# A change to a kernel

A Trainium2 kernel in raw Bass. Each change is traced through the code before it is run; then its result is given, and at the end why.

## The inputs

The reference program's inputs, by name, type and shape:

~~~text
x: float32 [128, 32, 256]
itok_B_1_198: int32 [128]
itok_Bx257_0_4111: int32 [128, 257]
itok_B_37_3939: int32 [128]
L0_cond_weights: float32 [200, 32, 32]
L1_cond_Wq: float32 [256, 256]
L1_cond_Wk: float32 [128, 256]
L1_cond_Wv: float32 [128, 256]
L1_cond_Wo: float32 [256, 256]
L1_cond_q_norm_scale: float32 [32]
L1_cond_k_norm_scale: float32 [32]
L1_cond_k_blocks: float32 [4112, 4, 16, 32]
L1_cond_v_blocks: float32 [4112, 4, 16, 32]
~~~

## The kernel

This version passes the check below. Parts that the changes do not touch are left out, as marked.

~~~python
import numpy as np
import concourse.bass as bass
from concourse import mybir
from contextlib import ExitStack
F32 = mybir.dt.float32
I32 = mybir.dt.int32
ALU = mybir.AluOpType
ACT = mybir.ActivationFunctionType
AX = mybir.AxisListType
P = 128
B, T, D = 128, 32, 256
H, G, HD = 8, 4, 32
H2 = H // G
HALF = HD // 2
BLOCK, WINDOW = 16, 128
NBLK = 257
# ... lines 17 to 21 left out
BW = G * BLOCK * HD
TOK = G * HD
TPS = P // T
NT = B // TPS
NG = NT // 2
SLOTS = 11
PADDED = 16
BACK = WINDOW // BLOCK
WR = 3
# ... lines 31 to 36 stand in the diff
TWO_PI_A, TWO_PI_B = 6.28125, 0.0019350051879882812
TWO_PI_C = float(2 * np.pi - TWO_PI_A - TWO_PI_B)
ROUND = float(1.5 * 2 ** 23)
PI_IN = 3.1415925
def constants():
# ... lines 42 to 44 left out
    row = lambda a: np.tile(np.asarray(a, np.float64).reshape(1, -1), (P, 1))
    parts = {
# ... lines 47 to 55 left out
        "eps": np.full((P, 1), EPS),
        "slot": row(np.arange(SLOTS)),
# ... lines 58 to 67 stand in the diff
        at[name] = (n, a.shape[1])
        n += a.shape[1]
    return np.concatenate([a.astype(np.float32) for a in parts.values()], axis=1), at
def build(nc, at, x, cond, table, kv_lens, l0_w, wq, wk, wv, wo, q_scale, k_scale, k_blocks, v_blocks, consts, out):
    with ExitStack() as ctx:
        def sb(name, cols, dt=F32):
            return ctx.enter_context(nc.sbuf_tensor(name, [P, cols], dt))
        def sem(name):
            return ctx.enter_context(nc.semaphore(name))
        l0_rows = nc.dram_tensor("l0_rows", (B, T * HD), F32, kind="Internal").ap()
        new_kv = nc.dram_tensor("new_kv", (B * T, 2 * TOK), F32, kind="Internal").ap()
        upd = [nc.dram_tensor(n, (NW, BW), F32, kind="Internal").ap() for n in ("updated_k", "updated_v")]
        X = sb("x_res", NT * D)
        Q = sb("q_rows", NT * D)
        CST = sb("consts", consts.shape[1])
        WO_T = sb("wo_t", H2 * D)
        WQ_T = sb("wq_t", 2 * D)[:, :]
        RSTD_Q = sb("rstd_q", NT * H)
        ROWS = sb("rows", 512)[:, :]
        small = sb("small", 520)
        ints = sb("ints", 120, I32)
        ARENA = sb("arena", 31744)
        def c(name, a=0, b=None):
            s, n = at[name]
            return CST[:, s + a:s + (n if b is None else b)]
        x3 = X[:, :].rearrange("p (j d) -> p j d", d=D)
        q3 = Q[:, :].rearrange("p (j d) -> p j d", d=D)
        used = [0]
        def cut(n):
            s = used[0]
            used[0] += n
            return small[:, s:s + n]
        kv_f, a_f, r_f = cut(1), cut(1), cut(1)
        slot_no, blk = cut(SLOTS), cut(PADDED)
        by_tile = cut(2 * NT)
        pos, hi, lo = cut(NT), cut(NT), cut(NT)
# ... lines 104 to 111 stand in the diff
            n_cols[0] += n
            return ints[:, s:s + n]
        kv_i, a_i, cond_i = icut(1), icut(1), icut(1)
        base_idx, win_idx = icut(WR), icut(WR * BLOCK)
        idx_cache, idx_upd = icut(NG), icut(NG)
# ... lines 117 to 132 stand in the diff
        A1 = R0 + 8192
        L0_W = region(A1, NT * HD).rearrange("p (j d) -> p j d", d=HD)
        W_DIAG = [region(A1 + 1024 + P * i, P) for i in range(8)]
        W_DIAG4 = [region(A1 + 1024 + 512 * i, 512).rearrange("p (j s d) -> p j s d", j=4, s=TPS) for i in range(2)]
# ... lines 137 to 172 stand in the diff
        cand_set, win_set, base_set, lhs_set, idx_ps, idx_set = (sem(n) for n in (
            "cand_set", "win_set", "base_set", "lhs_set", "idx_ps", "idx_set"))
        turned, kept_w, angles, sines, cosines, gains, tables_q, tables_k = (sem(n) for n in (
            "turned", "kept_w", "angles", "sines", "cosines", "gains", "tables_q", "tables_k"))
        l0_w_set, w_diag_set, l0_done, x1s_set, x1_kept, x1_turned, x1t_set, kv_done, kv_kept = (sem(n) for n in (
            "l0_w_set", "w_diag_set", "l0_done", "x1s_set", "x1_kept", "x1_turned", "x1t_set", "kv_done", "kv_kept"))
        k_squared, k_crossed, k_summed, k_added, k_root, k_roped, kv_stored = (sem(n) for n in (
            "k_squared", "k_crossed", "k_summed", "k_added", "k_root", "k_roped", "kv_stored"))
        xq_set, xq_turned, xqt_set, q_done, q_kept = (sem(n) for n in (
# ... lines 182 to 189 stand in the diff
        v_in = [sem(f"v_in{i}") for i in range(2)]
        kt_set, vt_set, q_scaled, qd_set, mask_set = (sem(n) for n in (
            "kt_set", "vt_set", "q_scaled", "qd_set", "mask_set"))
        scored, masked, probs, p_turned, p_kept, v_turned, v_kept = (sem(n) for n in (
# ... lines 194 to 197 left out
        KC, KN = 4, NT // 4
        QC, QN = 8, NT // 8
        def table_parts(cos_tab, sin_tab, g0):
            sin, cos = (a.rearrange("p (j f) -> p j f", f=HALF) for a in (ANG[1], ANG[2]))
            return [(tab[:, :, HALF * half:HALF * (half + 1)], trig,
# ... lines 203 to 208 stand in the diff
            sp.dma_start(kv_i, kv_lens.rearrange("(b o) -> b o", o=1)).then_inc(ints_in, 16)
            sp.dma_start(TBL_I, table).then_inc(ints_in, 16)
            sp.dma_start(CST[:, :], consts).then_inc(consts_in, 16)
# ... lines 212 to 239 stand in the diff
                    sp.wait_ge(y_set, 2 * g + b2 + 1)
                    sp.dma_start(out_tiles[bass.ds(2 * g + b2, 1)].rearrange("o p t -> p (o t)"),
                                 Y[b2]).then_inc(y_sent[b2], 16)
# ... lines 243 to 245 left out
        def _(pool):
            steps = [0]
            def link(ins):
                steps[0] += 1
                ins.then_inc(pool_step, 1)
                pool.wait_ge(pool_step, steps[0])
            pool.dma_start(cond_i, cond.rearrange("(b o) -> b o", o=1)).then_inc(cond_in, 16)
            pool.wait_ge(cond_in, 16)
            pool.indirect_dma_start(Q[:, 0:T * HD], None, l0_w.rearrange("s c d -> s (c d)"),
                                    bass.IndirectOffsetOnAxis(cond_i, 0), bounds_check=CONDS - 1,
# ... lines 256 to 263 stand in the diff
                wide = [P, 4, TPS, HD]
                pool.tensor_tensor(W_DIAG4[q % 2], L0_W[:, 4 * q:4 * q + 4, :].unsqueeze(2).to_broadcast(wide),
                                   c("same_quadrant").rearrange("p (s d) -> p s d", s=TPS).unsqueeze(1).to_broadcast(wide),
                                   ALU.mult).then_inc(w_diag_set, 1)
# ... lines 268 to 333 stand in the diff
                    pool.wait_ge(qd_set, n - 1)
                pool.tensor_tensor(QS[n % 2].rearrange("p (h d) -> p h d", d=HD),
# ... lines 336 to 346 left out
        def _(dve):
            steps = [0]
            def link(ins):
                steps[0] += 1
                ins.then_inc(dve_step, 1)
                dve.wait_ge(dve_step, steps[0])
# ... lines 353 to 362 left out
            link(dve.tensor_scalar(slot_no, c("slot"), a_f, -float(BACK), ALU.add, ALU.add))
            link(dve.tensor_scalar(slot_no, slot_no, 0.0, float(NBLK - 1), ALU.max, ALU.min))
            link(dve.memset(blk, SKIP))
            for s in range(SLOTS):
                dve.scalar_tensor_tensor(MATCHES[:, NBLK * s:NBLK * (s + 1)], c("column"), slot_no[:, s:s + 1], TBL,
                                         ALU.is_equal, ALU.mult, accum_out=blk[:, s:s + 1]).then_inc(dve_step, 1)
# ... lines 369 to 375 stand in the diff
            dve.wait_ge(spread_ps, 1)
            link(dve.tensor_scalar(pos, PS[6][:, 0:NT], c("t"), None, ALU.add))
# ... lines 378 to 398 left out
            dve.tensor_scalar(a2, a2, -2.0, 1.0, ALU.mult, ALU.add).then_inc(cosines, 1)
            dve.wait_ge(cosines, 1)
            for part in table_parts(COS_K, SIN_K, 2 * HD):
# ... lines 402 to 428 stand in the diff
            steps[0] += SLOTS
            dve.wait_ge(dve_step, steps[0])
# ... lines 431 to 435 left out
            place = c("seq_of_slot").unsqueeze(2).to_broadcast([P, 8, PADDED])
            link(dve.tensor_tensor(lhs[0], blk.unsqueeze(1).to_broadcast([P, 8, PADDED]), place, ALU.mult))
# ... lines 438 to 464 stand in the diff
                qt = q3[:, tiles, :].rearrange("p j (h d) -> p j h d", d=HD)
                ta, tb = (a.rearrange("p (j h d) -> p j h d", j=QN, h=H) for a in (TA, TB))
                wide = [P, QN, H, HD]
                dve.wait_ge(q_squared, n + 1)
                dve.tensor_reduce(ss, SQ.rearrange("p (h d) -> p h d", d=HD), AX.X, ALU.add).then_inc(q_summed, 1)
                dve.tensor_tensor(ta, qt, COS_Q[:, tiles, :].unsqueeze(2).to_broadcast(wide), ALU.mult).then_inc(dve_step, 1)
                for half in range(2):
                    dve.tensor_tensor(tb[:, :, :, HALF * half:HALF * (half + 1)],
                                      qt[:, :, :, HALF * (1 - half):HALF * (2 - half)],
                                      SIN_Q[:, tiles, HALF * half:HALF * (half + 1)].unsqueeze(2).to_broadcast([P, QN, H, HALF]),
                                      ALU.mult).then_inc(dve_step, 1)
                dve.wait_ge(dve_step, base + 4 * n + 3)
                dve.tensor_tensor(qt, ta, tb, ALU.add).then_inc(dve_step, 1)
                dve.wait_ge(q_root, n + 1)
# ... lines 479 to 501 stand in the diff
                dve.wait_ge(got[p], 16 * (g - p) + 32)
                cols = slice(BW // 2 * half, BW // 2 * (half + 1))
                dve.transpose(turned[p][:, cols].rearrange("p (g k o) -> p g o k", g=G // 2, o=BLOCK),
                              buf[p][:, cols].rearrange("p (g o d) -> p g o d", g=G // 2, d=HD)).then_inc(done, 1)
            unit = dve.alloc_register("units_scored")
            dve.reg_mov(unit, 0)
            def spread_q(n, b2):
                dve.wait_ge(q_scaled, n + 1)
                for rg in range(TPS):
                    ins = dve.transpose(QD[b2][T * rg:T * (rg + 1), :, T * rg:T * (rg + 1)],
                                        QS[b2][T * rg:T * (rg + 1), :].rearrange("p (h d) -> p h d", d=HD))
                ins.then_inc(qd_set, 1)
            def mask_lower(n):
                dve.tensor_scalar(LOWER, c("neg_dist"), lo[:, bass.ds(n, 1)], 0.0, ALU.add, ALU.max).then_inc(mask_set, 1)
            def mask(n, b2):
                dve.wait_ge(mask_set, 2 * n + 1)
                dve.scalar_tensor_tensor(MASK[b2], c("dist"), hi[:, bass.ds(n, 1)], LOWER, ALU.subtract, ALU.max).then_inc(mask_set, 1)
# ... lines 519 to 525 stand in the diff
                    dve.tensor_tensor_reduce(out=PR[b2][:, h, :], in0=PS[S_BANK[b2][g]][:, KEYS * h2:KEYS * (h2 + 1)],
                                             in1=MASK[b2], scale=1.0, scalar=HUGE, op0=ALU.add, op1=ALU.min,
                                             accum_out=NMAX[b2][:, h:h + 1]).then_inc(masked, 1)
# ... lines 529 to 545 left out
            def stage(n, m, i):
# ... lines 547 to 572 left out
                    scale_o(n - 2, b2)
                if new:
# ... lines 575 to 587 stand in the diff
                for m in range(4):
                    stage(4 * i + m, m, i)
# ... lines 590 to 592 left out
        def _(act):
# ... lines 594 to 616 left out
            def tiles8(k):
                for u in range(8):
                    j, slot = 8 * k + u, u % 2
                    static = isinstance(k, int)
                    turned_x1(j, slot)
                    if not static or j + 1 < NT:
                        stage_x1(j + 1, 1 - slot)
                        keep_x1(j + 1, 1 - slot)
                    if not static or j:
                        keep_kv(j - 1, 1 - slot)
            stage_x1(0, 0)
            keep_x1(0, 0)
            tiles8(0)
            with act.Fori(1, NT // 8 - 1) as k:
# ... lines 631 to 638 stand in the diff
            def keep_q(j, slot):
                act.wait_ge(q_done, j + 1)
                act.activation(Q[:, bass.ds(D * j, D)], PS[4 + slot][:, 0:D], ACT.Copy).then_inc(q_kept, 1)
            def root_q(n):
# ... lines 643 to 681 stand in the diff
                    act.wait_ge(masked, 8 * n + h + 1)
                    act.activation(PR[b2][:, h, :], PR[b2][:, h, :], ACT.Exp, bias=NMAX[b2][:, h:h + 1], scale=-1.0,
                                   accum_out=SUMS[b2][:, h:h + 1]).then_inc(probs, 1)
# ... lines 685 to 715 left out
        def _(pe):
# ... lines 717 to 723 left out
            for e in range(H2):
                for o in range(2):
                    ins = pe.transpose(PS[2][:, D * e + P * o:D * e + P * (o + 1)],
                                       W_RAW[:, 4 + o, P * e:P * (e + 1)], ident)
            ins.then_inc(turned, 1)
            pe.wait_ge(spread_rhs, 2)
            pe.matmul(PS[6][:, 0:2 * NT], c("token_of_seq"), by_tile, start=True, stop=True).then_inc(spread_ps, 1)
# ... lines 731 to 739 stand in the diff
                    pe.wait_ge(x1s_set, j + 1)
                    for half in range(2):
                        ins = pe.transpose(PS[2 + slot][:, P * half:P * (half + 1)], X1S[slot][:, P * half:P * (half + 1)], ident)
# ... lines 743 to 759 stand in the diff
            ins.then_inc(idx_ps, 1)
# ... lines 761 to 778 stand in the diff
                ago = S_AGO[b2][g]
                if not isinstance(n, int) or 4 * n + g >= ago:
                    pe.wait_ge(masked, 8 * n + 2 * (g - ago + 1))
                for h2 in range(H2):
                    ins = pe.matmul(PS[S_BANK[b2][g]][:, KEYS * h2:KEYS * (h2 + 1)], QD[b2][:, H2 * g + h2, :],
# ... lines 784 to 867 left out
    ins = {
        "x": x, "cond": itok_B_1_198, "table": itok_Bx257_0_4111, "kv_lens": itok_B_37_3939, "l0_w": L0_cond_weights,
        "wq": L1_cond_Wq, "wk": L1_cond_Wk, "wv": L1_cond_Wv, "wo": L1_cond_Wo,
        "q_scale": L1_cond_q_norm_scale, "k_scale": L1_cond_k_norm_scale,
        "k_blocks": L1_cond_k_blocks, "v_blocks": L1_cond_v_blocks, "consts": table,
    }
# ... lines 874 to 879 left out
~~~

## The check

Each version is built for the chip and then run in the instruction-level simulator with its race detector on. The run must end, and the outputs must be finite and agree with the reference within bounds. A version can fail by a data race, a semaphore race, a deadlock, NaN or inf, wrong values, a read of memory that it has not written, or a refusal by the build. The simulator fills memory that was never written with NaN and refuses most reads of bytes that still belong to an earlier tile. The race detector takes semaphore waits and drains, with what follows from them, as order. Queue order serves between TensorE's matmuls and transposes, except in the row-tile case below; on another engine it does not order a compute instruction's write after an earlier compute instruction's read, whatever the distance. It also counts as data races, when nothing orders them, two engines on one PSUM bank and 32-partition quadrant, reads included; two matmuls from different row tiles of one tiling mode into one bank and quadrant; and two Pool instructions in which different Q7 cores both read or both write the same 16 partitions, the cores being counted from each operand's start partition. A wait on an engine's compute instruction covers its earlier compute instructions. Most reads of SBUF or PSUM bytes last written under another tensor's name are refused, padding included.

## Change 1, to the kernel above

~~~diff
--- before.py
+++ after.py
@@ -31,6 +31,8 @@
 KEYS = SLOTS * BLOCK
 CH = KEYS // 2
 NW = WR * B
+SPREAD = (0, 2, 1)
+ORDER = (2, 0, 1)
 SKIP = 65536.0
 BIG = float(2.0 ** 100)
 HUGE = 3.0e38
@@ -58,10 +60,10 @@
         "column": row(np.arange(NBLK)),
         "inv_freq": row(1.0 / np.float32(THETA) ** (np.arange(HALF, dtype=np.float32) / np.float32(HALF))),
         "off": row(np.arange(BLOCK)),
-        "first_token": row(T * np.arange(B) + 1),
+        "first_code": row(T * np.arange(B) + BLOCK + 1),
         "dist": row(dist * BIG),
         "neg_dist": row(-dist * BIG),
-        "writer": row(np.arange(NW) + 1),
+        "writer": row([B * j + b + 1 for j in SPREAD for b in range(B)]),
     }
     at, n = {}, 0
     for name, a in parts.items():
@@ -104,8 +106,8 @@
         qk_gain = cut(4 * HD)
         match, miss = cut(SLOTS), cut(SLOTS)
         ss, sd = cut(HD), cut(HD)
-        won = small[:, 460:508]
-        assert used[0] <= 460
+        won, won_whole = cut(WR * BLOCK), cut(WR)
+        assert used[0] <= 520
         n_cols = [0]
         def icut(n):
             s = n_cols[0]
@@ -117,16 +119,10 @@
         def region(s, n):
             return ARENA[:, s:s + n]
         BASE = [[region(4096 * j + 2048 * kv, BW) for kv in range(2)] for j in range(WR)]
-        W_RAW = region(0, 1536).rearrange("p (o d) -> p o d", d=D)
-        TBL_I = ARENA[:, 1536:1536 + NBLK].bitcast(I32)
-        TBL = region(1536 + NBLK, NBLK)
-        ANG = [region(2050 + 512 * i, NT * HALF) for i in range(3)]
-        EQ = region(3586, WR * NW)
-        JUNK = region(4738, NW)
-        DIAG = region(5122, 512)
-        CAND = region(5634, WR * BLOCK * B).rearrange("p (o j b) -> p o j b", j=WR, b=B)
-        MATCHES = region(5634, SLOTS * NW)
-        LHS = [region(5634 + 4224 + P * i, P) for i in range(2)]
+        W_RAW = region(8192, 1536).rearrange("p (o d) -> p o d", d=D)
+        TBL_I = ARENA[:, 9728:9728 + NBLK].bitcast(I32)
+        TBL = region(9728 + NBLK, NBLK)
+        ANG = [region(10242 + 512 * i, NT * HALF) for i in range(3)]
         R0 = 12288
         MERGE = [region(R0 + 4096 * j, BLOCK * 2 * TOK) for j in range(WR)]
         ROW = region(R0, NT * 2 * TOK).rearrange("p (j c) -> p j c", c=2 * TOK)
@@ -137,36 +133,46 @@
         W_KV = region(A1 + 2048, 2 * D).rearrange("p (c n) -> p c n", c=2)
         X1S = [region(A1 + 2560 + D * i, D) for i in range(2)]
         X1T = [region(A1 + 3072 + D * i, D) for i in range(2)]
-        SS_K, SD_K = region(A1 + 3584, NT * G), region(A1 + 3584 + NT * G, NT * G)
         SQ, TA, TB = (region(24576 + 1024 * i, 1024) for i in range(3))
+        DIAG = SQ[:, 0:512]
+        JUNK = [region(25600 + 2 * B * i, 2 * B) for i in range(8)]
         TABS = [region(27648 + 1024 * i, NT * HD).rearrange("p (j d) -> p j d", d=HD) for i in range(4)]
         COS_Q, SIN_Q, COS_K, SIN_K = TABS
-        XQS = [region(29696 + D * i, D) for i in range(2)]
-        XQT = [region(30208 + D * i, D) for i in range(2)]
-        KG = [region(2048 * i, BW) for i in range(2)]
-        VG = [region(4096 + 2048 * i, BW) for i in range(2)]
-        KT = [region(8192 + 2048 * i, BW) for i in range(2)]
-        VT = [region(12288 + 2048 * i, BW) for i in range(2)]
-        PR = [region(16384 + H * KEYS * i, H * KEYS).rearrange("p (h k) -> p h k", k=KEYS) for i in range(2)]
-        PT = [region(19200 + 2048 * i, 2048) for i in range(2)]
-        VR = [region(23296 + 1024 * i, 1024) for i in range(2)]
-        QD = [region(25344 + 1024 * i, 1024).rearrange("p (h n) -> p h n", n=P) for i in range(2)]
-        AT = [region(27392 + D * i, D) for i in range(2)]
-        RB = region(27904, D)
-        Y = [region(28160 + D * i, D) for i in range(2)]
-        R32 = [region(28672 + D * i, D) for i in range(2)]
-        QS = [region(29184 + D * i, D) for i in range(2)]
-        MASK = [region(29696 + KEYS * i, KEYS) for i in range(2)]
-        LOWER = region(30048, KEYS)
-        NMAX = [region(30224 + H * i, H) for i in range(2)]
-        SUMS = [region(30240 + H * i, H) for i in range(2)]
+        SS_K, SD_K = RSTD_Q[:, 0:NT * G], RSTD_Q[:, NT * G:2 * NT * G]
+        def spare(at_, n):
+            return Q[:, T * HD + at_:T * HD + at_ + n]
+        MATCHES = spare(0, SLOTS * NW)
+        CAND = spare(0, BLOCK * 2 * B).rearrange("p (o j b) -> p o j b", j=2, b=B)
+        COVERS = spare(4224, BLOCK * B).rearrange("p (o b) -> p o b", b=B)
+        EQ = spare(4224, WR * NW)
+        LHS = [spare(4224 + WR * NW + P * i, P) for i in range(2)]
+        CODE = spare(4224 + 2048, WR * B)
+        XQS = sb("xq_now", D)[:, :]
+        XQT = [sb(f"xq_turned{i}", D)[:, :] for i in range(2)]
+        KG = [region(24576, BW), region(28672, BW)]
+        VG = [region(26624, BW), region(0, BW)]
+        KT = [region(12288, BW), region(2048, BW)]
+        VT = [region(14336, BW), region(4096, BW)]
+        PR = [region(6144 + H * KEYS * i, H * KEYS).rearrange("p (h k) -> p h k", k=KEYS) for i in range(2)]
+        QD = [region(8960 + 1024 * i, 1024).rearrange("p (h n) -> p h n", n=P) for i in range(2)]
+        AT = [region(11008 + D * i, D) for i in range(2)]
+        R32 = [region(11520 + D * i, D) for i in range(2)]
+        RB = region(12032, D)
+        PT = [region(16384 + 2048 * i, 2048) for i in range(2)]
+        VR = [region(20480 + 1024 * i, 1024) for i in range(2)]
+        Y = [region(22528 + D * i, D) for i in range(2)]
+        QS = [region(23040 + D * i, D) for i in range(2)]
+        MASK = [region(23552 + KEYS * i, KEYS) for i in range(2)]
+        LOWER = region(23904, KEYS)
+        NMAX = [region(24080 + H * i, H) for i in range(2)]
+        SUMS = [region(24096 + H * i, H) for i in range(2)]
         PS = [ctx.enter_context(nc.psum_tensor(f"bank{i}", [P, 512], F32)) for i in range(8)]
         S_BANK = ((0, 1, 2, 0), (1, 2, 0, 1))
         S_AGO = ((2, 2, 5, 3), (3, 3, 3, 3))
         O_PS, R_PS, Y_PS = PS[6][:, 0:D], PS[7][:, 0:D], PS[7][:, D:2 * D]
         consts_in, ints_in, w_in, gain_in, l0_got, l0_kept, l0_in = (sem(n) for n in (
             "consts_in", "ints_in", "w_in", "gain_in", "l0_got", "l0_kept", "l0_in"))
-        x_in, cond_in = sem("x_in"), sem("cond_in")
+        x_first_in, x_in, cond_in = sem("x_first_in"), sem("x_in"), sem("cond_in")
         dve_step, pool_step, act_step = sem("dve_step"), sem("pool_step"), sem("act_step")
         spread_rhs, spread_ps, diag_set, rows_ps, rows_set = (sem(n) for n in (
             "spread_rhs", "spread_ps", "diag_set", "rows_ps", "rows_set"))
@@ -182,8 +188,9 @@
             "xq_set", "xq_turned", "xqt_set", "q_done", "q_kept"))
         base_in = [sem(f"base_in{j}") for j in range(WR)]
         won_in = [sem(f"won_in{j}") for j in range(WR)]
-        laid_k, laid_v, merged_k, merged_v, upd_stored = (sem(n) for n in (
-            "laid_k", "laid_v", "merged_k", "merged_v", "upd_stored"))
+        laid_k, laid_v, laid_v2, merged_k, merged_v = (sem(n) for n in (
+            "laid_k", "laid_v", "laid_v2", "merged_k", "merged_v"))
+        upd_stored = [sem(f"upd_stored{j}") for j in range(WR)]
         q_squared, q_summed, q_root, q_rstd = (sem(n) for n in ("q_squared", "q_summed", "q_root", "q_rstd"))
         cleared = sem("cleared")
         k_in = [sem(f"k_in{i}") for i in range(2)]
@@ -203,6 +210,14 @@
                      qk_gain[:, g0 + g:g0 + g + HALF].unsqueeze(1).to_broadcast([P, NT, HALF]))
                     for tab, half, trig, g in ((cos_tab, 0, cos, 0), (cos_tab, 1, cos, HALF),
                                                (sin_tab, 0, sin, HD + HALF), (sin_tab, 1, sin, 0))]
+        def lay(copy, merge, base, kv, done, *more):
+            copy(merge.rearrange("p (o c) -> p o c", o=BLOCK)[:, :, TOK * kv:TOK * (kv + 1)]
+                 .rearrange("p o (g d) -> p g o d", g=G),
+                 base[kv].rearrange("p (g o d) -> p g o d", g=G, o=BLOCK), *more).then_inc(done, 1)
+        def lay_back(copy, base, merge, kv, done, *more):
+            copy(base[kv].rearrange("p (g o d) -> p g o d", g=G, o=BLOCK),
+                 merge.rearrange("p (o c) -> p o c", o=BLOCK)[:, :, TOK * kv:TOK * (kv + 1)]
+                 .rearrange("p o (g d) -> p g o d", g=G), *more).then_inc(done, 1)
         block = ctx.enter_context(nc.Block())
         @block.sync
         def _(sp):
@@ -212,28 +227,29 @@
             sp.dma_start(W_RAW[:, 0:2, :], wq.rearrange("(o p) d -> p o d", p=P)).then_inc(w_in, 16)
             sp.dma_start(W_RAW[:, 2, :], wk).then_inc(w_in, 16)
             sp.dma_start(W_RAW[:, 3, :], wv).then_inc(w_in, 16)
+            sp.wait_ge(l0_got, 16)
+            sp.dma_start(l0_rows, Q[:, 0:T * HD]).then_inc(l0_kept, 16)
+            sp.dma_start(qk_gain[:, 0:HD], q_scale.rearrange("(o d) -> o d", o=1).to_broadcast([P, HD])).then_inc(gain_in, 16)
+            sp.dma_start(qk_gain[:, 2 * HD:3 * HD], k_scale.rearrange("(o d) -> o d", o=1).to_broadcast([P, HD])).then_inc(gain_in, 16)
             for o in range(2):
                 for e in range(H2):
                     sp.dma_start(W_RAW[:, 4 + o, P * e:P * (e + 1)].rearrange("p (g d) -> p g d", d=HD),
                                  wo[P * o:P * (o + 1), :].rearrange("p (g e d) -> p e g d", e=H2, d=HD)[:, e]).then_inc(w_in, 16)
-            sp.dma_start(qk_gain[:, 0:HD], q_scale.rearrange("(o d) -> o d", o=1).to_broadcast([P, HD])).then_inc(gain_in, 16)
-            sp.dma_start(qk_gain[:, 2 * HD:3 * HD], k_scale.rearrange("(o d) -> o d", o=1).to_broadcast([P, HD])).then_inc(gain_in, 16)
-            sp.wait_ge(l0_got, 16)
-            sp.dma_start(l0_rows, Q[:, 0:T * HD]).then_inc(l0_kept, 16)
             x_tiles = x.rearrange("(j s) c t -> (s c) j t", s=TPS)
-            for n in range(2):
-                sp.dma_start(x3[:, 16 * n:16 * n + 16, :], x_tiles[:, 16 * n:16 * n + 16, :]).then_inc(x_in, 16)
-            sp.wait_ge(l0_kept, 16)
-            sp.dma_start(L0_W, l0_rows.rearrange("(j s) (c d) -> (s c) j d", s=TPS, d=HD)).then_inc(l0_in, 16)
+            for n in range(4):
+                if n == 1:
+                    sp.wait_ge(l0_kept, 16)
+                    sp.dma_start(L0_W, l0_rows.rearrange("(j s) (c d) -> (s c) j d", s=TPS, d=HD)).then_inc(l0_in, 16)
+                sp.dma_start(x3[:, 8 * n:8 * n + 8, :], x_tiles[:, 8 * n:8 * n + 8, :]).then_inc(x_in if n else x_first_in, 16)
             for n in range(KC):
                 sp.wait_ge(k_roped, n + 1)
                 sp.dma_start(new_kv.rearrange("(j p) c -> p j c", p=P)[:, KN * n:KN * (n + 1), :],
                              ROW[:, KN * n:KN * (n + 1), :]).then_inc(kv_stored, 16)
-            for j in range(WR):
-                sp.wait_ge(merged_k, j + 1)
-                sp.dma_start(upd[0][P * j:P * (j + 1), :], BASE[j][0]).then_inc(upd_stored, 16)
-                sp.wait_ge(merged_v, j + 1)
-                sp.dma_start(upd[1][P * j:P * (j + 1), :], BASE[j][1]).then_inc(upd_stored, 16)
+            for i, j in enumerate(ORDER):
+                sp.wait_ge(merged_k, i + 1)
+                sp.dma_start(upd[0][P * j:P * (j + 1), :], BASE[j][0]).then_inc(upd_stored[j], 16)
+                sp.wait_ge(merged_v, i + 1)
+                sp.dma_start(upd[1][P * j:P * (j + 1), :], BASE[j][1]).then_inc(upd_stored[j], 16)
             out_tiles = out.rearrange("(j s) c t -> j (s c) t", s=TPS)
             with sp.Fori(0, NG) as g:
                 for b2 in range(2):
@@ -256,8 +272,10 @@
                                     oob_is_err=False).then_inc(l0_got, 16)
             pool.wait_ge(l0_in, 16)
             pool.wait_ge(consts_in, 16)
-            pool.tensor_tensor(L0_W, L0_W, c("eye_t").unsqueeze(1).to_broadcast([P, NT, HD]), ALU.add).then_inc(l0_w_set, 1)
-            pool.wait_ge(l0_w_set, 1)
+            def add_eye(n):
+                pool.tensor_tensor(L0_W[:, 8 * n:8 * n + 8, :], L0_W[:, 8 * n:8 * n + 8, :],
+                                   c("eye_t").unsqueeze(1).to_broadcast([P, 8, HD]), ALU.add).then_inc(l0_w_set, 1)
+                pool.wait_ge(l0_w_set, n + 1)
             def w_diag(q):
                 if q >= 2:
                     pool.wait_ge(l0_done, 4 * (q - 1))
@@ -268,66 +286,78 @@
             def table_q(n):
                 pool.tensor_tensor(*table_parts(COS_Q, SIN_Q, 0)[n], ALU.mult).then_inc(tables_q, 1)
             def key_squares(n):
-                tiles = slice(KN * n, KN * (n + 1))
-                k = ROW[:, tiles, 0:TOK]
+                k = ROW[:, KN * n:KN * (n + 1), 0:TOK]
                 pool.wait_ge(kv_kept, KN * (n + 1))
                 if n:
                     pool.wait_ge(k_summed, n)
                 pool.tensor_tensor(SQ.rearrange("p (j c) -> p j c", c=TOK), k, k, ALU.mult).then_inc(k_squared, 1)
-                if n:
-                    pool.wait_ge(k_added, n)
-                k4 = k.rearrange("p j (g d) -> p j g d", d=HD)
-                tb = TB.rearrange("p (j g d) -> p j g d", g=G, d=HD)
-                for half in range(2):
-                    pool.tensor_tensor(tb[:, :, :, HALF * half:HALF * (half + 1)],
-                                       k4[:, :, :, HALF * (1 - half):HALF * (2 - half)],
-                                       SIN_K[:, tiles, HALF * half:HALF * (half + 1)].unsqueeze(2)
-                                       .to_broadcast([P, KN, G, HALF]), ALU.mult).then_inc(k_crossed, 1)
-            for q in range(8):
-                w_diag(q)
-                if q == 1:
-                    pool.wait_ge(cosines, 1)
-                    pool.wait_ge(gains, 1)
-                if q in (2, 3, 4, 5):
-                    table_q(q - 2)
-                if q == 5:
-                    pool.wait_ge(tables_k, 4)
-                    key_squares(0)
-            for n in range(1, KC):
-                key_squares(n)
-            pool.wait_ge(win_set, 1)
-            pool.wait_ge(base_set, 1)
-            pool.wait_ge(idx_set, 2)
-            for j in range(WR):
+            def get_base(j):
                 for kv, cache in enumerate((k_blocks, v_blocks)):
                     pool.indirect_dma_start(BASE[j][kv], None, cache.rearrange("n g o d -> n (g o d)"),
                                             bass.IndirectOffsetOnAxis(base_idx[:, j:j + 1], 0),
                                             bounds_check=CACHE - 1, oob_is_err=False).then_inc(base_in[j], 16)
+            for q in range(8):
+                if q % 2 == 0:
+                    add_eye(q // 2)
+                w_diag(q)
+                if q == 1:
+                    pool.wait_ge(base_set, 1)
+                    get_base(0)
+                    get_base(1)
+                    pool.wait_ge(cosines, 1)
+                    pool.wait_ge(gains, 1)
+                if q in (2, 3):
+                    table_q(2 * q - 4)
+                    table_q(2 * q - 3)
+                if q == 4:
+                    pool.wait_ge(kept_w, 5)
+                    pool.wait_ge(tables_k, 4)
+                    pool.wait_ge(tables_q, 4)
+                    get_base(2)
+                if q == 5:
+                    key_squares(0)
+            for n in range(1, KC - 1):
+                key_squares(n)
+            pool.wait_ge(base_in[2], 32)
+            pool.wait_ge(kv_done, NT)
+            lay(pool.tensor_copy, MERGE[2], BASE[2], 1, laid_v2)
+            pool.wait_ge(win_set, 1)
             pool.wait_ge(kv_stored, 16 * KC)
-            for j in range(WR):
-                pool.wait_ge(laid_k, j + 1)
-                pool.wait_ge(laid_v, j + 1)
+            for i, j in enumerate(ORDER):
+                pool.wait_ge(laid_k, i + 1)
+                if i:
+                    pool.wait_ge(laid_v, i)
+                else:
+                    pool.wait_ge(laid_v2, 1)
                 for o in range(BLOCK):
                     pool.indirect_dma_start(MERGE[j][:, 2 * TOK * o:2 * TOK * (o + 1)], None, new_kv,
                                             bass.IndirectOffsetOnAxis(win_idx[:, BLOCK * j + o:BLOCK * j + o + 1], 0),
                                             bounds_check=B * T - 1, oob_is_err=False).then_inc(won_in[j], 16)
-            pool.wait_ge(upd_stored, 16 * 2 * WR)
-            for i in range(2):
-                pool.memset(KG[i], 0.0).then_inc(cleared, 1)
-                pool.memset(VG[i], 0.0).then_inc(cleared, 1)
-            pool.wait_ge(cleared, 4)
-            def gather(g, buf, got, cache, new):
+            def gather_cache(g, buf, got, cache):
                 pool.indirect_dma_start(buf[g % 2], None, cache.rearrange("n g o d -> n (g o d)"),
                                         bass.IndirectOffsetOnAxis(idx_cache[:, g:g + 1], 0),
                                         bounds_check=CACHE - 1, oob_is_err=False).then_inc(got[g % 2], 16)
+            def gather_new(g, buf, got, new):
                 pool.wait_ge(got[g % 2], 32 * (g // 2) + 16)
                 pool.indirect_dma_start(buf[g % 2], None, new,
                                         bass.IndirectOffsetOnAxis(idx_upd[:, g:g + 1], 0),
                                         bounds_check=NW - 1, oob_is_err=False).then_inc(got[g % 2], 16)
+            def gather(g, buf, got, cache, new):
+                gather_cache(g, buf, got, cache)
+                gather_new(g, buf, got, new)
             keys, values = (KG, k_in, k_blocks, upd[0]), (VG, v_in, v_blocks, upd[1])
+            pool.wait_ge(idx_set, 2)
+            pool.wait_ge(cleared, 3)
+            gather_cache(0, *keys[:3])
+            gather_cache(0, *values[:3])
+            gather_cache(1, *keys[:3])
+            pool.wait_ge(cleared, 4)
+            gather_cache(1, *values[:3])
+            for j in range(WR):
+                pool.wait_ge(upd_stored[j], 32)
             for g in range(2):
-                gather(g, *keys)
-                gather(g, *values)
+                for what in (keys, values):
+                    gather_new(g, what[0], what[1], what[3])
             pool.wait_ge(q_rstd, QC)
             for n in range(NT):
                 if n >= 2:
@@ -369,7 +399,7 @@
             steps[0] += SLOTS
             dve.wait_ge(dve_step, steps[0])
             for j in range(WR):
-                dve.tensor_scalar(DIAG[:, B * j:B * (j + 1)], c("ident"), blk[:, BACK + j:BACK + j + 1], None,
+                dve.tensor_scalar(DIAG[:, B * j:B * (j + 1)], c("ident"), blk[:, BACK + SPREAD[j]:BACK + SPREAD[j] + 1], None,
                                   ALU.mult).then_inc(diag_set, 1)
             dve.tensor_scalar(DIAG[:, NW:NW + B], c("ident"), r_f, None, ALU.mult).then_inc(diag_set, 1)
             dve.tensor_copy(base_idx, blk[:, BACK:BACK + WR]).then_inc(base_set, 1)
@@ -402,27 +432,45 @@
                 dve.tensor_tensor(*part, ALU.mult).then_inc(tables_k, 1)
             dve.wait_ge(rows_set, 1)
             per_off = [P, BLOCK, B]
-            r_row = ROWS[:, NW:NW + B].unsqueeze(1).to_broadcast(per_off)
-            first, second, third = (CAND[:, :, j, :] for j in range(WR))
-            link(dve.tensor_tensor(third, c("off").unsqueeze(2).to_broadcast(per_off), r_row, ALU.subtract))
-            link(dve.tensor_tensor(second, third, c("first_token").unsqueeze(1).to_broadcast(per_off), ALU.add))
-            link(dve.scalar_tensor_tensor(first, third, 0.0, second, ALU.is_ge, ALU.mult))
-            link(dve.tensor_scalar(second, second, float(2 * BLOCK), None, ALU.add))
-            link(dve.scalar_tensor_tensor(third, third, 0.0, second, ALU.is_lt, ALU.mult))
-            link(dve.tensor_scalar(second, second, float(BLOCK), None, ALU.subtract))
+            r_row = ROWS[:, NW:NW + B]
+            codes = [CODE[:, B * j:B * (j + 1)] for j in range(WR)]
+            dve.tensor_tensor(COVERS, c("off").unsqueeze(2).to_broadcast(per_off),
+                              r_row.unsqueeze(1).to_broadcast(per_off), ALU.is_ge).then_inc(dve_step, 1)
+            steps[0] += 1
+            link(dve.tensor_tensor(codes[0], c("first_code"), r_row, ALU.subtract))
+            for j in (1, 2):
+                dve.tensor_scalar(codes[j], codes[0], float(BLOCK * j), None, ALU.add).then_inc(dve_step, 1)
+            steps[0] += 2
+            dve.wait_ge(dve_step, steps[0])
+            dve.tensor_tensor(CAND[:, :, 0, :], COVERS, codes[0].unsqueeze(1).to_broadcast(per_off), ALU.mult).then_inc(dve_step, 1)
+            steps[0] += 1
+            link(dve.scalar_tensor_tensor(CAND[:, :, 1, :], COVERS, 0.0, codes[2].unsqueeze(1).to_broadcast(per_off),
+                                          ALU.is_equal, ALU.mult))
             for j in range(WR):
                 dve.tensor_scalar(EQ[:, NW * j:NW * (j + 1)], ROWS[:, 0:NW], blk[:, BACK + j:BACK + j + 1], None,
                                   ALU.is_equal).then_inc(dve_step, 1)
             steps[0] += WR
             dve.wait_ge(dve_step, steps[0])
+            first = steps[0]
+            def last_writer(n, same, codes_, to):
+                if n >= len(JUNK):
+                    dve.wait_ge(dve_step, first + n - len(JUNK) + 1)
+                dve.tensor_tensor_reduce(out=JUNK[n % len(JUNK)][:, 0:codes_.shape[-1]], in0=same, in1=codes_, scale=1.0,
+                                         scalar=0.0, op0=ALU.mult, op1=ALU.max, accum_out=to).then_inc(dve_step, 1)
             for j in range(WR):
                 for o in range(BLOCK):
-                    link(dve.tensor_tensor_reduce(
-                        out=JUNK, in0=EQ[:, NW * j:NW * (j + 1)], in1=CAND[:, o, :, :].rearrange("p j b -> p (j b)"),
-                        scale=1.0, scalar=0.0, op0=ALU.mult, op1=ALU.max,
-                        accum_out=won[:, BLOCK * j + o:BLOCK * j + o + 1]))
-            link(dve.tensor_scalar(JUNK[:, 0:WR * BLOCK], won, 0.0, SKIP, ALU.is_equal, ALU.mult))
-            dve.scalar_tensor_tensor(win_idx, won, -1.0, JUNK[:, 0:WR * BLOCK], ALU.add, ALU.add).then_inc(win_set, 1)
+                    last_writer(BLOCK * j + o, EQ[:, NW * j:NW * j + 2 * B], CAND[:, o, :, :].rearrange("p j b -> p (j b)"),
+                                won[:, BLOCK * j + o:BLOCK * j + o + 1])
+            for j in range(WR):
+                last_writer(WR * BLOCK + j, EQ[:, NW * j + 2 * B:NW * (j + 1)], codes[1], won_whole[:, j:j + 1])
+            steps[0] = first + WR * (BLOCK + 1)
+            dve.wait_ge(dve_step, steps[0])
+            won3 = won.rearrange("p (j o) -> p j o", o=BLOCK)
+            link(dve.tensor_tensor(won3, won3, won_whole.unsqueeze(2).to_broadcast([P, WR, BLOCK]), ALU.max))
+            nobody = JUNK[0][:, 0:WR * BLOCK]
+            link(dve.tensor_scalar(nobody, won, 0.0, SKIP, ALU.is_equal, ALU.mult))
+            link(dve.tensor_tensor(won3, won3, c("off").unsqueeze(1).to_broadcast([P, WR, BLOCK]), ALU.add))
+            dve.scalar_tensor_tensor(win_idx, won, -float(BLOCK + 1), nobody, ALU.add, ALU.add).then_inc(win_set, 1)
             for s in range(SLOTS):
                 dve.scalar_tensor_tensor(MATCHES[:, NW * s:NW * (s + 1)], ROWS[:, 0:NW], blk[:, s:s + 1], c("writer"),
                                          ALU.is_equal, ALU.mult).then_inc(dve_step, 1)
@@ -438,27 +486,35 @@
             link(dve.tensor_scalar(miss, match, 0.0, SKIP, ALU.is_equal, ALU.mult))
             link(dve.scalar_tensor_tensor(blk[:, 0:SLOTS], match, -1.0, miss, ALU.add, ALU.add))
             dve.tensor_tensor(lhs[1], blk.unsqueeze(1).to_broadcast([P, 8, PADDED]), place, ALU.mult).then_inc(lhs_set, 1)
+            for n in range(KC):
+                tiles = slice(KN * n, KN * (n + 1))
+                k4 = ROW[:, tiles, 0:TOK].rearrange("p j (g d) -> p j g d", d=HD)
+                ta, tb = (a.rearrange("p (j g d) -> p j g d", g=G, d=HD) for a in (TA, TB))
+                dve.wait_ge(kv_kept, KN * (n + 1))
+                dve.tensor_tensor(ta, k4, COS_K[:, tiles, :].unsqueeze(2).to_broadcast([P, KN, G, HD]),
+                                  ALU.mult).then_inc(dve_step, 1)
+                for half in range(2):
+                    dve.tensor_tensor(tb[:, :, :, HALF * half:HALF * (half + 1)],
+                                      k4[:, :, :, HALF * (1 - half):HALF * (2 - half)],
+                                      SIN_K[:, tiles, HALF * half:HALF * (half + 1)].unsqueeze(2)
+                                      .to_broadcast([P, KN, G, HALF]), ALU.mult).then_inc(dve_step, 1)
+                steps[0] += 3
+                dve.wait_ge(k_squared, n + 1)
+                dve.tensor_reduce(SS_K[:, HD * n:HD * (n + 1)], SQ.rearrange("p (h d) -> p h d", d=HD), AX.X,
+                                  ALU.add).then_inc(k_summed, 1)
+                dve.wait_ge(dve_step, steps[0])
+                link(dve.tensor_tensor(k4, ta, tb, ALU.add))
+            for n, (a, b) in enumerate(((0, KC - 1), (KC - 1, KC))):
+                dve.wait_ge(k_root, n + 1)
+                link(dve.reciprocal(SD_K[:, HD * a:HD * b], SD_K[:, HD * a:HD * b]))
+                for m in range(a, b):
+                    k4 = ROW[:, KN * m:KN * (m + 1), 0:TOK].rearrange("p j (g d) -> p j g d", d=HD)
+                    dve.tensor_tensor(k4, k4, SD_K[:, HD * m:HD * (m + 1)].rearrange("p (j g) -> p j g", g=G)
+                                      .unsqueeze(3).to_broadcast([P, KN, G, HD]), ALU.mult).then_inc(k_roped, 1)
+            dve.wait_ge(k_roped, KC)
             dve.wait_ge(idx_ps, 1)
             dve.tensor_copy(idx_cache, PS[6][:, 0:NG]).then_inc(idx_set, 1)
             dve.tensor_copy(idx_upd, PS[6][:, NG:2 * NG]).then_inc(idx_set, 1)
-            for n in range(KC):
-                k4 = ROW[:, KN * n:KN * (n + 1), 0:TOK].rearrange("p j (g d) -> p j g d", d=HD)
-                wide = [P, KN, G, HD]
-                dve.wait_ge(k_squared, n + 1)
-                dve.tensor_reduce(SS_K[:, HD * n:HD * (n + 1)], SQ.rearrange("p (h d) -> p h d", d=HD), AX.X,
-                                  ALU.add).then_inc(k_summed, 1)
-                link(dve.tensor_tensor(TA.rearrange("p (j g d) -> p j g d", g=G, d=HD), k4,
-                                       COS_K[:, KN * n:KN * (n + 1), :].unsqueeze(2).to_broadcast(wide), ALU.mult))
-                dve.wait_ge(k_crossed, 2 * n + 2)
-                dve.tensor_tensor(k4, TA.rearrange("p (j g d) -> p j g d", g=G, d=HD),
-                                  TB.rearrange("p (j g d) -> p j g d", g=G, d=HD), ALU.add).then_inc(k_added, 1)
-                dve.wait_ge(k_added, n + 1)
-            dve.wait_ge(k_root, 1)
-            link(dve.reciprocal(SD_K, SD_K))
-            for n in range(KC):
-                k4 = ROW[:, KN * n:KN * (n + 1), 0:TOK].rearrange("p j (g d) -> p j g d", d=HD)
-                dve.tensor_tensor(k4, k4, SD_K[:, HD * n:HD * (n + 1)].rearrange("p (j g) -> p j g", g=G)
-                                  .unsqueeze(3).to_broadcast([P, KN, G, HD]), ALU.mult).then_inc(k_roped, 1)
             base = steps[0]
             def rotate_q(n):
                 tiles = bass.ds(QN * n, QN)
@@ -479,23 +535,21 @@
                 dve.reciprocal(RSTD_Q[:, bass.ds(QN * H * n, QN * H)], sd).then_inc(q_rstd, 1)
                 dve.wait_ge(dve_step, base + 4 * n + 4)
             dve.wait_ge(tables_q, 4)
-            rotate_q(0)
-            rotate_q(1)
             dve.wait_ge(kv_stored, 16 * KC)
-            for j in range(WR):
+            for j in ORDER[1:]:
                 dve.wait_ge(base_in[j], 32)
-                dve.tensor_copy(MERGE[j].rearrange("p (o c) -> p o c", o=BLOCK)[:, :, TOK:2 * TOK]
-                                .rearrange("p o (g d) -> p g o d", g=G),
-                                BASE[j][1].rearrange("p (g o d) -> p g o d", g=G, o=BLOCK)).then_inc(laid_v, 1)
-            with dve.Fori(2, QC) as n:
+                lay(dve.tensor_copy, MERGE[j], BASE[j], 1, laid_v)
+            with dve.Fori(0, QC) as n:
                 rotate_q(n)
             steps[0] = base + 4 * QC
-            for j in range(WR):
+            for i, buf in enumerate((KG[0], VG[0], KG[1])):
+                dve.memset(buf, 0.0).then_inc(cleared, 1)
+            for j in ORDER:
                 dve.wait_ge(won_in[j], 16 * BLOCK)
-                dve.tensor_copy(BASE[j][1].rearrange("p (g o d) -> p g o d", g=G, o=BLOCK),
-                                MERGE[j].rearrange("p (o c) -> p o c", o=BLOCK)[:, :, TOK:2 * TOK]
-                                .rearrange("p o (g d) -> p g o d", g=G)).then_inc(merged_v, 1)
-            dve.wait_ge(upd_stored, 16 * 2 * WR)
+                lay_back(dve.tensor_copy, BASE[j], MERGE[j], 1, merged_v)
+            dve.wait_ge(upd_stored[ORDER[1]], 32)
+            dve.memset(VG[1], 0.0).then_inc(cleared, 1)
+            dve.wait_ge(upd_stored[ORDER[0]], 32)
             for b2 in range(2):
                 link(dve.memset(QD[b2], 0.0))
             def turn(buf, turned, got, done, g, p, half):
@@ -519,7 +573,7 @@
             def lower(n, b2, g):
                 dve.wait_ge(mask_set, 2 * n + 2)
                 dve.reg_add(unit, unit, 1)
-                dve.wait_ge(upd_stored, 16 * 2 * WR)
+                dve.wait_ge(cleared, 4)
                 dve.wait_ge(scored, unit)
                 for h2 in range(H2):
                     h = H2 * g + h2
@@ -575,13 +629,14 @@
                     lower(n, b2, 3)
                 if more:
                     turn(*turn_args, g + 1, 1 - p, 1)
+            dve.wait_ge(merged_k, 1)
+            mask_lower(0)
+            mask(0, 0)
+            spread_q(0, 0)
             for half in range(2):
                 turn(KG, KT, k_in, kt_set, 0, 0, half)
             for half in range(2):
                 turn(VG, VT, v_in, vt_set, 0, 0, half)
-            spread_q(0, 0)
-            mask_lower(0)
-            mask(0, 0)
             for n in range(4):
                 stage(n, n, 0)
             with dve.Fori(1, NT // 4 - 1) as i:
@@ -631,8 +686,20 @@
                 tiles8(k)
             tiles8(NT // 8 - 1)
             keep_kv(NT - 1, 1)
-            def stage_xq(j, slot):
-                act.activation(XQS[slot], X[:, bass.ds(D * j, D)], ACT.Copy).then_inc(xq_set, 1)
+            act.wait_ge(k_summed, KC - 1)
+            act.activation(SD_K[:, 0:HD * (KC - 1)], SS_K[:, 0:HD * (KC - 1)], ACT.Sqrt, bias=c("eps"),
+                           scale=1.0 / HD).then_inc(k_root, 1)
+            act.wait_ge(kv_kept, NT)
+            act.activation(SQ.rearrange("p (j c) -> p j c", c=TOK), ROW[:, KN * (KC - 1):NT, 0:TOK],
+                           ACT.Square).then_inc(k_squared, 1)
+            act.wait_ge(base_in[2], 32)
+            act.wait_ge(kv_done, NT)
+            lay(act.activation, MERGE[2], BASE[2], 0, laid_k, ACT.Copy)
+            act.wait_ge(k_summed, KC)
+            act.activation(SD_K[:, HD * (KC - 1):], SS_K[:, HD * (KC - 1):], ACT.Sqrt, bias=c("eps"),
+                           scale=1.0 / HD).then_inc(k_root, 1)
+            def stage_xq(j):
+                act.activation(XQS, X[:, bass.ds(D * j, D)], ACT.Copy).then_inc(xq_set, 1)
             def turned_xq(j, slot):
                 act.wait_ge(xq_turned, j + 1)
                 act.activation(XQT[slot], PS[2 + slot][:, 0:D], ACT.Copy).then_inc(xqt_set, 1)
@@ -643,39 +710,39 @@
                 act.wait_ge(q_summed, n + 1)
                 act.activation(sd, ss, ACT.Sqrt, bias=c("eps"), scale=1.0 / HD).then_inc(q_root, 1)
             def chunk_q(n):
+                static = isinstance(n, int)
                 for u in range(QN):
                     j, slot = QN * n + u, u % 2
                     turned_xq(j, slot)
-                    if not isinstance(j, int) or j + 1 < NT:
-                        stage_xq(j + 1, 1 - slot)
-                    if u:
+                    if not static or j + 1 < NT:
+                        stage_xq(j + 1)
+                    if not static or j:
                         keep_q(j - 1, 1 - slot)
-                keep_q(QN * n + QN - 1, 1)
+                    if u == 0 and (not static or n):
+                        square_q(n - 1)
+            def square_q(n):
                 if not isinstance(n, int) or n:
                     root_q(n - 1)
                 act.wait_ge(q_kept, QN * n + QN)
                 act.activation(SQ, Q[:, bass.ds(QN * D * n, QN * D)], ACT.Square).then_inc(q_squared, 1)
             act.wait_ge(x1_kept, NT)
-            act.wait_ge(k_added, KC)
-            act.activation(SD_K, SS_K, ACT.Sqrt, bias=c("eps"), scale=1.0 / HD).then_inc(k_root, 1)
-            stage_xq(0, 0)
+            act.wait_ge(idx_ps, 1)
+            stage_xq(0)
             chunk_q(0)
+            act.wait_ge(kv_stored, 16 * KC)
+            for j in ORDER[1:]:
+                act.wait_ge(base_in[j], 32)
+                lay(act.activation, MERGE[j], BASE[j], 0, laid_k, ACT.Copy)
             chunk_q(1)
-            act.wait_ge(kv_stored, 16 * KC)
-            for j in range(WR):
-                act.wait_ge(base_in[j], 32)
-                act.activation(MERGE[j].rearrange("p (o c) -> p o c", o=BLOCK)[:, :, 0:TOK]
-                               .rearrange("p o (g d) -> p g o d", g=G),
-                               BASE[j][0].rearrange("p (g o d) -> p g o d", g=G, o=BLOCK), ACT.Copy).then_inc(laid_k, 1)
             with act.Fori(2, QC - 1) as n:
                 chunk_q(n)
             chunk_q(QC - 1)
+            keep_q(NT - 1, 1)
+            square_q(QC - 1)
             root_q(QC - 1)
-            for j in range(WR):
+            for j in ORDER:
                 act.wait_ge(won_in[j], 16 * BLOCK)
-                act.activation(BASE[j][0].rearrange("p (g o d) -> p g o d", g=G, o=BLOCK),
-                               MERGE[j].rearrange("p (o c) -> p o c", o=BLOCK)[:, :, 0:TOK]
-                               .rearrange("p o (g d) -> p g o d", g=G), ACT.Copy).then_inc(merged_k, 1)
+                lay_back(act.activation, BASE[j], MERGE[j], 0, merged_k, ACT.Copy)
             def exps(n, b2, g):
                 for h2 in range(H2):
                     h = H2 * g + h2
@@ -731,9 +798,16 @@
             pe.wait_ge(diag_set, 4)
             pe.matmul(PS[7][:, :], c("ones"), DIAG, start=True, stop=True).then_inc(rows_ps, 1)
             def layer0(k, u):
+                if isinstance(k, int) and 8 * k + u == 8:
+                    pe.wait_ge(x_in, 48)
                 if u % 4 == 0:
                     pe.wait_ge(w_diag_set, 2 * k + u // 4 + 1)
                 pe.matmul(PS[u % 2][:, 0:D], W_DIAG[u % 8], X[:, bass.ds(D * (8 * k + u), D)], start=True, stop=True).then_inc(l0_done, 1)
+            def project_kv(slot):
+                for half in range(2):
+                    ins = pe.matmul(PS[4 + slot][:, 0:D], X1T[slot][:, P * half:P * (half + 1)], W_KV[:, half, :],
+                                    start=(half == 0), stop=(half == 1))
+                ins.then_inc(kv_done, 1)
             def tiles8(k):
                 for u in range(8):
                     j, slot = 8 * k + u, u % 2
@@ -743,17 +817,17 @@
                     ins.then_inc(x1_turned, 1)
                     if not isinstance(k, int) or j + 1 < NT:
                         layer0(k, u + 1)
-                    pe.wait_ge(x1t_set, j + 1)
-                    for half in range(2):
-                        ins = pe.matmul(PS[4 + slot][:, 0:D], X1T[slot][:, P * half:P * (half + 1)], W_KV[:, half, :],
-                                        start=(half == 0), stop=(half == 1))
-                    ins.then_inc(kv_done, 1)
-            pe.wait_ge(x_in, 32)
+                    if not isinstance(k, int) or j:
+                        project_kv(1 - slot)
             pe.wait_ge(kept_w, 5)
+            pe.wait_ge(x_first_in, 16)
             layer0(0, 0)
-            with pe.Fori(0, NT // 8 - 1) as k:
+            tiles8(0)
+            with pe.Fori(1, NT // 8 - 1) as k:
                 tiles8(k)
             tiles8(NT // 8 - 1)
+            pe.wait_ge(x1t_set, NT)
+            project_kv(1)
             pe.wait_ge(lhs_set, 1)
             for i in range(2):
                 ins = pe.matmul(PS[6][:, NG * i:NG * (i + 1)], LHS[i], c("in_group"), start=True, stop=True)
@@ -761,18 +835,22 @@
             def turn_xq(j, slot):
                 pe.wait_ge(xq_set, j + 1)
                 for half in range(2):
-                    ins = pe.transpose(PS[2 + slot][:, P * half:P * (half + 1)], XQS[slot][:, P * half:P * (half + 1)], ident)
+                    ins = pe.transpose(PS[2 + slot][:, P * half:P * (half + 1)], XQS[:, P * half:P * (half + 1)], ident)
                 ins.then_inc(xq_turned, 1)
-            def project_q(j, slot):
-                pe.wait_ge(xqt_set, j + 1)
+            def project_q(slot):
                 for half in range(2):
                     ins = pe.matmul(PS[4 + slot][:, 0:D], XQT[slot][:, P * half:P * (half + 1)],
                                     WQ_T[:, D * half:D * (half + 1)], start=(half == 0), stop=(half == 1))
                 ins.then_inc(q_done, 1)
-            with pe.Fori(0, NT // 2) as i:
+            turn_xq(0, 0)
+            turn_xq(1, 1)
+            project_q(0)
+            with pe.Fori(1, NT // 2) as i:
                 for u in range(2):
                     turn_xq(2 * i + u, u)
-                    project_q(2 * i + u, u)
+                    project_q(1 - u)
+            pe.wait_ge(xqt_set, NT)
+            project_q(1)
             def keys_of(buf, g, b2):
                 return buf[:, 512 * g + 256 * b2:512 * g + 256 * b2 + KEYS]
             def score(n, b2, p, g):
~~~

### Trace

1. Hunks, in diff order.
   - Constants: `SPREAD`, `ORDER`, `first_code`, and a reordered `writer`.
   - Small and arena map: `won` and `won_whole` are cut. `W_RAW`, `TBL`, `ANG` move to 8192..11778. `DIAG` and `JUNK` go into SQ/TA/TB, `SS_K`/`SD_K` into `RSTD_Q`, and `MATCHES`, `CAND`, `EQ`, `LHS`, `CODE` into Q from column 1024. `XQS`/`XQT` become own tensors, and the attention buffers move.
   - Semaphores: `x_first_in`, `laid_v2`, `upd_stored[j]`.
   - SP: load order, x in four parts, stores in `ORDER`.
   - Pool: `add_eye` in parts, early `get_base`, `lay` of `MERGE[2]`, split gathers.
   - DVE: candidate arithmetic, key rotation, clears, ordering.
   - ACT: last square, two roots, single `XQS`, later `square_q`.
   - PE: `project_kv` and `project_q` one tile late.

2. Space. `small`: 190 columns through `lo`, then 128+22+64+48+3 = 455, under 520. SBUF columns: X 8192, Q 8192, WO_T 512, WQ_T 512, RSTD_Q 256, ROWS 512, small 520, ints 120, ARENA 31744, XQ 768 make 51328, or 205312 bytes. Limit about 208 KiB, leaving about 1,900 columns for CST. Printed constants: 1+11+257+16+16+128+176+176+384 = 1165. The others used in printed lines (ident, ones, token_of_seq, same_quadrant at 128 each, eye_t 32, in_group 16, seq_of_slot 8, t 1) give 569. Total 1734, or 212248 bytes in all. It fits by about 600 bytes; lines 47 to 55 are left out, so this is an estimate.

3. Q spare area: 7168 columns. MATCHES 0..4224, CAND 0..4096, COVERS 4224..6272, EQ 4224..5376, LHS 5376..5632, CODE 6272..6656. Does EQ overwrite COVERS too early? CAND's second half is under `link`, whose count includes the first half. MATCHES over CAND follows the wait for `first + WR * (BLOCK + 1)`. `keep_q` later overwrites it all, after `act.wait_ge(idx_ps, 1)`, which follows `lhs_set` and the PE reads of LHS. Columns 0..1024 are released through `l0_kept`, `l0_in`, `w_diag_set` and PE.

4. Values. The code is `T*b + 17 - r + 16j`, at least 2. `codes[0]` is kept where off >= r, `codes[2]` where not, and `codes[1]` always. DIAG lays blocks 0, 2, 1, so the first 256 EQ columns match CAND's two parts and the last 128 match `codes[1]`. Adding off and subtracting 17 gives `T*b + 16j + off - r`, the old token. No writer gives at least 65519, beyond `B * T - 1`. `writer` names natural rows, which agree with `upd` rows `P*j`. `nobody` is computed before off is added, under `link`.

5. JUNK ring: trip 8 waits for `first + 1`, trip 50 for `first + 43`; each covers the write 8 back. There are 48+3 = 51 increments, as `steps[0]` says. TA overwrites JUNK after later links, which cover the `win_idx` read. DIAG under SQ: Pool first writes SQ after `kv_kept` 8, downstream of the PE matmul on DIAG.

6. BASE. BASE[0] and [1] lie in 0..8192, now unused before them. BASE[2] covers W_RAW, TBL, ANG; `get_base(2)` waits `kept_w` 5, `tables_k` 4 and `tables_q` 4. DVE's TBL reads precede `tables_k`. The W_RAW copies are left out, but 5 is the count PE already takes as all weights kept.

7. PE kv pipeline. At tile j PE waits `x1s_set` j+1. ACT issues `turned_x1(j-1)` before `stage_x1(j)`, so X1T of j-1 is ready for `project_kv(1 - slot)`. `keep_kv(j-3)` also precedes it, so bank 4 or 5 is free. ACT overwrites X1T at j after `x1_turned` j+1, which covers project j-2. Tile 31 has `x1t_set` 32. ACT's `keep_kv(j-1)` needs project j-1, while PE's earlier `layer0(j+1)` needs nothing later from ACT: no cycle. At j = 7 `layer0(0, 8)` is static and waits `x_in` 48, all three parts.

8. MERGE[2] (20480..24576) covers L0_W, W_DIAG, W_KV, X1S and X1T. Pool and ACT wait `kv_done` 32. Pool's own L0_W reads are ordered through `w_diag_set` and PE, and ACT's `keep_x1(31)` precedes `turned_x1(31)`. Pool writes the V columns, ACT the K columns. MERGE[0] and [1] cover ROW and wait `kv_stored` 64.

9. Keys. `k_squared` has two incrementers: Pool three, ACT one. Can ACT's count early? It follows `act.wait_ge(k_summed, KC - 1)`, itself after DVE's wait for 3, so no semaphore race. The same wait frees SQ. DVE rewrites k4 only after `k_squared` n+1. Roots: SD_K 0..96 and 96..128 are disjoint. `k_roped` totals 4, and its wait precedes rotate's writes over `RSTD_Q`. ACT's second root waits `k_summed` 4, which DVE reaches before asking for `k_root`.

10. Queries. With one `XQS`, `stage_xq(j+1)` follows `turned_xq(j)`, which waits on the transposes reading it. PE runs turn 0, turn 1, project 0, then turn 2..31 with project 1..30, then project 31 after `xqt_set` 32. As in step 7, `xq_set` j+1 covers turned j-1 and keep j-3. `square_q(0)` runs in chunk 1 after `keep_q(3)`: `q_kept` is 4. In chunk 2 `square_q(1)` first calls `root_q(0)`. The end gives `square_q(7)`, `root_q(6)`, `root_q(7)`. DVE needs `q_root` n+1 before asking for `q_squared` n+2, and ACT roots n before squaring n+1, so it advances.

11. Merge. `ORDER` 2, 0, 1: `laid_k` 1, 2, 3 come in that order; `laid_v` 1, 2 serve tiles 0, 1 and `laid_v2` serves 2. Each `won_in` reaches 256 and each `upd_stored` 32.

12. Clears. KG[0], VG[0], KG[1] (24576..30720) cover SQ, TA, TB and the tables. The last trip of `rotate_q` waits `base + 4 * n + 4`, covering those reads. The Trainium skill warns that DVE program order does not secure a same-engine read after write; here the semaphore wait is present. VG[1] is BASE[0][0], cleared after `upd_stored[0]`; QD (8960..11008) is in BASE[2], after `upd_stored[2]`. Pool issues the won gathers before waiting `cleared`, so DVE's `won_in` wait has no cycle.

13. Does PR (6144..8960), partly BASE[1], lack a wait now that `lower` waits only `cleared` 4? DVE's `turn` waits `k_in[0]` 32, whose second half Pool issues after all three `upd_stored`. That also covers VT[1], PT and VR. LOWER and MASK lie in MERGE[2]: ACT's read is closed by `merged_k` 1, DVE's own by `upd_stored[2]`. `spread_q(0, 0)` before the turns needs `q_scaled` 1; Pool's path to it needs only `cleared` 4, already issued, and QS is written after all stores.

14. Every traced dependency closes. The riskiest new access is DVE's and ACT's writing of PR over BASE[1], closed by `pool.wait_ge(upd_stored[j], 32)` ahead of `gather_new` and DVE's wait on `k_in`. The remaining doubts are the SBUF margin of about 600 bytes and left-out lines. The forecast is a pass.

Verdict before the run: it passes the check (chance of passing: 83 in 100).

### Result

The version passed the check.

## Why change 1 passed

A near version failed with a data race:

~~~text
RaceCondition: Single-core race (core 0)
READ(x_res) without proper synchronization with prior op WRITE(x_res) that updates x_in1 to 16, but this READ only waited on x_in1 >= 0. The prior op is SDMA packets on HWDGE queue of SP (qSPDynamicHW) engines 0,1,2,3,4,5,6,7,8,9,10,11,12,13,14,15 (#15 on engine 0).
Prior Instruction I-69 :  SP DMACopy out=[dt.float32@x_res_set+2048:[[8192, 128], [256, 8], [1, 256]]] in=[dt.float32@in_x_set+262144:[[256, 128], [32768, 8], [1, 256]]] queue=qSPDynamicHW mode=Copy oob_is_err=True cce_op=AluOpType.bypass single_packet=False ant_dge_precooked=True  update:S[x_in1]+=16
[cut]
~~~

From that version to this one:

~~~diff
--- before.py
+++ after.py
@@ -173,5 +173,5 @@
         consts_in, ints_in, w_in, gain_in, l0_got, l0_kept, l0_in = (sem(n) for n in (
             "consts_in", "ints_in", "w_in", "gain_in", "l0_got", "l0_kept", "l0_in"))
-        x_in, cond_in = [sem(f"x_in{n}") for n in range(4)], sem("cond_in")
+        x_first_in, x_in, cond_in = sem("x_first_in"), sem("x_in"), sem("cond_in")
         dve_step, pool_step, act_step = sem("dve_step"), sem("pool_step"), sem("act_step")
         spread_rhs, spread_ps, diag_set, rows_ps, rows_set = (sem(n) for n in (
@@ -241,5 +241,5 @@
                     sp.wait_ge(l0_kept, 16)
                     sp.dma_start(L0_W, l0_rows.rearrange("(j s) (c d) -> (s c) j d", s=TPS, d=HD)).then_inc(l0_in, 16)
-                sp.dma_start(x3[:, 8 * n:8 * n + 8, :], x_tiles[:, 8 * n:8 * n + 8, :]).then_inc(x_in[n], 16)
+                sp.dma_start(x3[:, 8 * n:8 * n + 8, :], x_tiles[:, 8 * n:8 * n + 8, :]).then_inc(x_in if n else x_first_in, 16)
             for n in range(KC):
                 sp.wait_ge(k_roped, n + 1)
@@ -799,4 +799,6 @@
             pe.matmul(PS[7][:, :], c("ones"), DIAG, start=True, stop=True).then_inc(rows_ps, 1)
             def layer0(k, u):
+                if isinstance(k, int) and 8 * k + u == 8:
+                    pe.wait_ge(x_in, 48)
                 if u % 4 == 0:
                     pe.wait_ge(w_diag_set, 2 * k + u // 4 + 1)
@@ -819,5 +821,5 @@
                         project_kv(1 - slot)
             pe.wait_ge(kept_w, 5)
-            pe.wait_ge(x_in[0], 16)
+            pe.wait_ge(x_first_in, 16)
             layer0(0, 0)
             tiles8(0)
~~~

`layer0` reads `X[:, bass.ds(D * (8 * k + u), D)]`, and SP now loads X in four DMAs of eight tiles each. PE's opening wait, `pe.wait_ge(x_first_in, 16)`, covers only tiles 0 to 7. Tile 8 is first read one tile early, from the last trip of `tiles8(0)`, as `layer0(0, 8)`. There `k` is the integer 0, so the test `8 * k + u == 8` holds and `pe.wait_ge(x_in, 48)` is emitted. The three later loads add 16 each, so 48 needs all of them complete. By the Trainium skill's DMA page only the full increment shows that data has landed, so sharing one semaphore is sound at the full sum. Tiles 9 to 31 follow on PE behind that wait.

The near version gave each load its own `x_in[n]`, and its differing lines hold only `pe.wait_ge(x_in[0], 16)`. The message says a READ of `x_res` "only waited on x_in1 >= 0" against the DMA at `x_res_set+2048`. Column 2048 is 8 tiles of 256, the `n == 1` load. The cut message does not name the reader; likely it is the matmul of tile 8. The deciding rule is the message's: a read needs proper synchronization with the DMA's write, here a wait that covers the DMA's increment. The pass is a simulator result and settles nothing about the chip.

The trace in hindsight. The forecast was right. Step 7 decided it: "`layer0(0, 8)` is static and waits `x_in` 48, all three parts", which is the line whose absence failed the near version. Step 14 ranked PR over BASE[1] as riskiest instead; its closing line holds too.

Step 13 is false in "Pool's path to it needs only `cleared` 4": Pool also waits `idx_set` 2, the first gathers' completions, `upd_stored[j]` 32 for all three tiles and `q_rstd` 8. None of these needs DVE's `spread_q(0, 0)`, so no cycle follows. Step 12 is loose in "and the tables": 24576..30720 covers `COS_Q`, `SIN_Q` and `COS_K`, while `SIN_K` begins at 30720; the wait it names is enough either way.

The pass settles step 2's doubt about SBUF space, whose total was an estimate over left-out lines 47 to 55, and step 6's reliance on unprinted `kept_w` copies, as far as the simulator goes.

To carry over. When one input load is split into several DMAs, find the first read of each part, prefetches one tile ahead included, and check that a wait before it reaches the full sum of that part's semaphore.
